# A change to a kernel

A Trainium2 kernel in raw Bass. Each change is traced through the code before it is run; then its result is given, and at the end why.

## The reference

~~~python
import numpy as np
import jax
import jax.numpy as jnp
def _softmax(x, axis=-1):
    return jax.nn.softmax(x, axis=axis)
def _gelu(x):
    return jax.nn.gelu(x, approximate=True)
def _silu(x):
    return jax.nn.silu(x)
def _sigmoid(x):
    return jax.nn.sigmoid(x)
def _layernorm(x, axis=-1, eps=1e-05):
    m = jnp.mean(x, axis=axis, keepdims=True)
    v = jnp.var(x, axis=axis, keepdims=True)
    return (x - m) / jnp.sqrt(v + eps)
def _scatter_add(tgt, idx, src, axis=0):
    return tgt.at[idx].add(src)
def _segment_sum(src, seg, n):
    return jax.ops.segment_sum(src, seg, n)
kernel_name = 'mk_adj_resnorm_d2_adj_r2_bc81e4'
def setup_inputs(seed: int=0):
    np.random.seed(seed)
    _w = jnp.asarray
    def _rec_inputs():
        import jax
        import jax.numpy as jnp
        _gk = jax.random.key(seed)
        x = -0.0005207 + 1.001 * jax.random.normal(jax.random.fold_in(_gk, 1), (8192, 128), jnp.float32)
        _a = jax.random.bernoulli(jax.random.fold_in(_gk, 2), 0.00195312, (8192, 8192))
        _a = jnp.logical_or(_a, jnp.swapaxes(_a, -1, -2))
        _a = jnp.logical_or(_a, jnp.eye(8192, dtype=bool))
        adj = _a.astype(jnp.int32)
        return (x, adj)
    x, adj = _rec_inputs()
    def _L0_gnn_setup():
        import jax, jax.numpy as jnp
        import numpy as np
        N = 4096
        D_IN = 128
        D_OUT = 128
        NEG_INF = -9000000000000000.0
        key = jax.random.key(seed)
        k1, k2, k3, k4 = jax.random.split(key, 4)
        node_features = jax.random.normal(k1, (N, D_IN), dtype=jnp.float32)
        adjacency_matrix = jax.random.randint(k2, (N, N), 0, 2, dtype=jnp.int32)
        W = jax.random.normal(k3, (D_OUT, D_IN), dtype=jnp.float32) / np.sqrt(D_IN)
        b_W = jnp.zeros((D_OUT,), dtype=jnp.float32)
        a_vec = jax.random.normal(k4, (2 * D_OUT,), dtype=jnp.float32) / np.sqrt(2 * D_OUT)
        b_a = jnp.zeros((1,), dtype=jnp.float32)
        return {'node_features': node_features, 'adjacency_matrix': adjacency_matrix, 'W': W, 'b_W': b_W, 'a_vec': a_vec, 'b_a': b_a}
    _L0_gnn_all = _L0_gnn_setup()
    _L0_gnn_in = {k: v for k, v in _L0_gnn_all.items() if k in ('W', 'b_W', 'a_vec', 'b_a')}
    del _L0_gnn_all
    def _L1_gnn_setup():
        import jax, jax.numpy as jnp
        import numpy as np
        N, IN_DIM, OUT_DIM = (4096, 128, 128)
        NEG_INF = -1000000000.0
        key = jax.random.key(seed)
        k1, k2, k3, k4 = jax.random.split(key, 4)
        X = jax.random.normal(k1, (N, IN_DIM), dtype=jnp.float32)
        A = jax.random.randint(k2, (N, N), 0, 2).astype(jnp.int32)
        W_fc = jax.random.normal(k3, (IN_DIM, OUT_DIM), dtype=jnp.float32) * (1.0 / np.sqrt(IN_DIM))
        b_fc = jnp.zeros((OUT_DIM,), dtype=jnp.float32)
        w_att = jax.random.normal(k4, (2 * OUT_DIM,), dtype=jnp.float32) * (1.0 / np.sqrt(2 * OUT_DIM))
        b_att = jnp.zeros((), dtype=jnp.float32)
        return {'X': X, 'A': A, 'W_fc': W_fc, 'b_fc': b_fc, 'w_att': w_att, 'b_att': b_att}
    _L1_gnn_all = _L1_gnn_setup()
    _L1_gnn_in = {k: v for k, v in _L1_gnn_all.items() if k in ('W_fc', 'b_fc', 'w_att', 'b_att')}
    del _L1_gnn_all
    return {'x': x, 'adj': adj, 'L0_gnn_W': _L0_gnn_in['W'], 'L0_gnn_b_W': _L0_gnn_in['b_W'], 'L0_gnn_a_vec': _L0_gnn_in['a_vec'], 'L0_gnn_b_a': _L0_gnn_in['b_a'], 'L1_gnn_W_fc': _L1_gnn_in['W_fc'], 'L1_gnn_b_fc': _L1_gnn_in['b_fc'], 'L1_gnn_w_att': _L1_gnn_in['w_att'], 'L1_gnn_b_att': _L1_gnn_in['b_att']}
def reference(x, adj, L0_gnn_W, L0_gnn_b_W, L0_gnn_a_vec, L0_gnn_b_a, L1_gnn_W_fc, L1_gnn_b_fc, L1_gnn_w_att, L1_gnn_b_att):
    import jax
    import jax.numpy as jnp
    def _L0_gnn_ref(node_features, adjacency_matrix, W, b_W, a_vec, b_a):
        import jax, jax.numpy as jnp
        import numpy as np
        N = 4096
        D_IN = 128
        D_OUT = 128
        NEG_INF = -9000000000000000.0
        h = node_features @ W.T + b_W
        a1, a2 = (a_vec[:D_OUT], a_vec[D_OUT:])
        e = (h @ a1)[:, None] + (h @ a2)[None, :] + b_a[0]
        e = jnp.where(e > 0, e, 0.2 * e)
        scores = jnp.where(adjacency_matrix > 0, e, jnp.float32(NEG_INF))
        attention = jax.nn.softmax(scores, axis=1)
        h_prime = attention @ h
        return h_prime
    def _L1_gnn_ref(X, A, W_fc, b_fc, w_att, b_att):
        import jax, jax.numpy as jnp
        import numpy as np
        N, IN_DIM, OUT_DIM = (4096, 128, 128)
        NEG_INF = -1000000000.0
        H = X @ W_fc + b_fc
        d = H.shape[1]
        s_src = H @ w_att[:d]
        s_dst = H @ w_att[d:]
        scores = s_src[:, None] + s_dst[None, :] + b_att
        scores = jnp.where(A > 0, scores, jnp.float32(NEG_INF))
        alpha = jax.nn.softmax(scores, axis=1)
        return alpha @ H
    x = _layernorm(x + _L0_gnn_ref(x, adj, L0_gnn_W, L0_gnn_b_W, L0_gnn_a_vec, L0_gnn_b_a), axis=-1)
    x = _layernorm(x + _L1_gnn_ref(x, adj, L1_gnn_W_fc, L1_gnn_b_fc, L1_gnn_w_att, L1_gnn_b_att), axis=-1)
    return x
_drawn_inputs = setup_inputs
def setup_inputs(seed=0):
    import zlib
    import numpy as np
    out = dict(_drawn_inputs(seed))
    spreads = {'L0_gnn_b_W': (0.0, 0.1), 'L1_gnn_b_fc': (0.0, 0.1)}
    factors = {}
    for name, (base, spread) in spreads.items():
        noise = np.random.default_rng([zlib.crc32(name.encode()), seed]).standard_normal(out[name].shape)
        drawn = base * np.exp(spread * noise) if base else spread * noise
        out[name] = jnp.asarray(drawn.astype(out[name].dtype))
    for name, factor in factors.items():
        out[name] = (out[name] * factor).astype(out[name].dtype)
    return out
~~~

## The kernel

This version passes the check below. Parts that the changes do not touch are left out, as marked.

~~~python
def build_two_layer_gat(nc, x, adj, w0, w0t, b0_col, b0, a12, ba, w1, b1, watt, packer, eye, out):
    import concourse.bass as bass
    from concourse import mybir
    from contextlib import ExitStack
    dt = mybir.dt
    F32, F16, F8, U8, U16, I32 = dt.float32, dt.float16, dt.float8e4, dt.uint8, dt.uint16, dt.int32
    ALU, ACT, AX = mybir.AluOpType, mybir.ActivationFunctionType, mybir.AxisListType
    MAX = bass.bass_isa.ReduceOp.max
    ds = bass.ds
    P = 128
    N, D = x.shape
    TILES = N // P
    QUARTERS = 4
    CH = N // QUARTERS
    JQ = CH // P
    JH = TILES // 2
    DIGITS = 4
    GROUP = P // DIGITS
    WORDS = GROUP // 2
    HALF = D + 1
    COLS = 2 * HALF
# ... lines 22 to 24 left out
    GJ = 8
    NG = TILES // GJ
    SLOPE = 0.2
    EPS = 1e-5
    LO = 2.0 ** 11
    TOP = 2.0 ** 25
# ... lines 31 to 43 left out
    with ctx:
# ... lines 45 to 48 left out
        def sem(name):
            return ctx.enter_context(nc.semaphore(name))
        s2_row = sb("s2_row", [P, N], F32)
        wts_pos = sb("wts_pos", [P, TILES, COLS], F16)
        wts_neg = sb("wts_neg", [P, TILES, COLS], F16)
        adj_in = sb("adj_in", [P, QUARTERS, CH], I32)
        h1_all = adj_in[:, :, :].rearrange("p q c -> p (q c)").bitcast(F32).rearrange("p (t d) -> p t d", d=D)
        present = sb("present", [P, QUARTERS, CH], U8)
        words_in = present[:, :, :].rearrange("p q c -> p (q c)").bitcast(U16).rearrange(
            "p (s w) -> p s w", w=TILES * WORDS)
        branch = sb("branch", [P, QUARTERS, CH], U8)
        words = sb("words", [P, 2, TILES, WORDS], U16)
        masks = sb("masks", [P, 2, 2, TILES, P], U8)
        h_all = wts_neg[:, :, :].rearrange("p t c -> p (t c)").bitcast(F32)[:, 0:TILES * D].rearrange(
            "p (t d) -> p t d", d=D)
        x_in = masks[:, 1].rearrange("p a t i -> p (a t i)").bitcast(F32)[:, 0:XSLOTS * XT * D].rearrange(
            "p (b k d) -> p b k d", b=XSLOTS, k=XT)
# ... lines 66 to 71 stand in the diff
        num = sb("num", [P, HALF], F32)
        guarded = sb("guarded", [P, HALF], F32)
# ... lines 74 to 89 left out
        dn = sb("dn", [P, 2, TILES, 2], F16)
        ba_sb = sb("ba_sb", [P, 1], F32)
        s12 = sb("s12", [P, TILES, 2], F32)
        s_dst = sb("s_dst", [P, TILES], F32)
        thr = sb("thr", [P, TILES], F32)
        zM = sb("zM", [P, TILES], F32)
        zlow = sb("zlow", [P, TILES], F32)
        alpha = sb("alpha", [P, TILES], F32)
        beta = sb("beta", [P, TILES], F32)
        v = sb("v", [P, 2, TILES], F32)
        vK = sb("vK", [P, 2, TILES], F32)
        vD = total[:, 0:2 * TILES].rearrange("p (k t) -> p k t", k=2)
        chunk_stats = sb("chunk_stats", [P, 2, CHUNKS], F32)
        hmax_t = sb("hmax_t", [P, TILES], F32)
        cst = sb("cst", [P, 10], F32)
        sig_bias = sb("sig_bias", [P, 1], F32)
# ... lines 106 to 111 left out
        veps = sb("veps", [P, 1], F32)
# ... lines 113 to 115 left out
        acc_ps = [(bank[0], bank[1]), (bank[2], bank[3])]
# ... lines 117 to 121 left out
        const_in, eye_in, later_in = sem("const_in"), sem("eye_in"), sem("later_in")
        dve_const = sem("dve_const")
        x_in_landed = [sem(f"x_in_landed{k}") for k in range(XSLOTS)]
        small_done, h_rhs_ready = sem("small_done"), sem("h_rhs_ready")
        xT_done, xT_copied = sem("xT_done"), sem("xT_copied")
        h_done, h_added, h_out = sem("h_done"), sem("h_added"), sem("h_out")
        s2_done, s2_copied = sem("s2_done"), sem("s2_copied")
        setup = sem("setup")
        hmax_in, hmax_out = sem("hmax_in"), sem("hmax_out")
        xsum_ready, hsum_done = sem("xsum_ready"), sem("hsum_done")
# ... lines 132 to 138 stand in the diff
        packed, words_made = sem("packed"), sem("words_made")
        words_stored = [sem("words_stored0"), sem("words_stored1")]
        masks_made, acc_done, acc_copied = sem("masks_made"), sem("acc_done"), sem("acc_copied")
        x_res_landed = [sem("x_res_landed0"), sem("x_res_landed1")]
        fold, stats_made, veps_made, rstd_made = sem("fold"), sem("stats_made"), sem("veps_made"), sem("rstd_made")
        x1_made, x1T_done, x1T_copied, h1_done = sem("x1_made"), sem("x1T_done"), sem("x1T_copied"), sem("h1_done")
        h1_biased, h1_made, hsum_added = sem("h1_biased"), sem("h1_made"), sem("hsum_added")
        xh_stored = [sem("xh_stored0"), sem("xh_stored1")]
# ... lines 147 to 152 stand in the diff
        fold1, stats1, veps1, rstd1, out_made = sem("fold1"), sem("stats1"), sem("veps1"), sem("rstd1"), sem("out_made")
        out_stored = [sem("out_stored0"), sem("out_stored1")]
        act_passed, dve_passed, pe_passed = sem("act_passed"), sem("dve_passed"), sem("pe_passed")
# ... lines 156 to 161 stand in the diff
                sp.dma_start(x_in[:, k], x_chunks[k]).then_inc(x_in_landed[k], 16)
            with sp.Fori(1, CHUNKS // XSLOTS) as u:
                for k in range(XSLOTS):
                    sp.wait_ge(xT_done, XSLOTS * u - XSLOTS + k + 1)
                    sp.dma_start(x_in[:, k], x_chunks[ds(XSLOTS * u + k, 1)].rearrange(
                        "o p k d -> p (o k) d")).then_inc(x_in_landed[k], 16)
            def feed(t):
                for q in range(QUARTERS):
                    sp.wait_ge(present_made, 4 * (t - 1) + q + 1)
                    sp.dma_start(adj_in[:, q, :], adj_v[ds(t, 1), :, q, :].rearrange(
                        "o p c -> p (o c)")).then_inc(adj_landed[q], 16)
            def residual(t, b, first=False):
                if not first:
                    sp.wait_ge(fold, STEPS0 * (t - 1))
# ... lines 176 to 204 left out
            sp.wait_ge(present_made, 4 * TILES)
            def load_h1(g):
# ... lines 207 to 219 stand in the diff
                sp.dma_start(words_in[:, b, :], row(words_dram, t)).then_inc(words_landed[b], 16)
            def load_x1(t, b, first=False):
                if first:
                    sp.wait_ge(fold, STEPS0 * (TILES - 1 + b))
                else:
                    sp.wait_ge(fold1, 7 * (t - 1))
                sp.dma_start(x_res[:, b, :], xh_dram[ds(t, 1), :, 0:D].rearrange(
                    "o p d -> p (o d)")).then_inc(x1_landed[b], 16)
# ... lines 228 to 235 stand in the diff
                sp.wait_ge(xh_stored[b], 16 * JH)
            load_h1(NG - 1)
            for t in range(2):
                load_x1(t, t, first=True)
# ... lines 240 to 255 left out
        def _(act):
# ... lines 257 to 275 left out
            def make_present(t, q, nth):
                act.wait_ge(adj_landed[q], 16 * t + 16)
                if nth:
                    act.wait_ge(edges_made, 4 * t - 4 + q + 1)
                act.sem_inc(act_passed, 1)
                nc.scalar.activation(present[:, q, :].bitcast(F8), adj_in[:, q, :], ACT.Sigmoid,
                                     bias=sig_bias[:, 0:1], scale=64.0, saturate=False).then_inc(present_made, 1)
            PAIRS = CHUNKS // 2
# ... lines 284 to 286 left out
            for q in range(QUARTERS):
                first, last = max(1, q * PAIRS // QUARTERS), (q + 1) * PAIRS // QUARTERS
                if first < last:
                    with act.Fori(first, last) as u:
# ... lines 291 to 293 left out
                act.dma_start(adj_in[:, q, :], adj_v[0, :, q, :]).then_inc(adj_landed[q], 16)
                if q:
# ... lines 296 to 306 stand in the diff
                    act.wait_ge(masks_made, t - 1)
                    act.wait_ge(words_stored[b], 16 * free)
# ... lines 309 to 314 stand in the diff
                    act.wait_ge(fold, STEPS0 * (t - 2) + 1 if not isinstance(t, int) or t > 1 else 1)
                nc.scalar.mul(acc[:, b, 0:COLS], acc_ps[b][0][:, 0:COLS], alpha[:, ds(t, 1)])
                nc.scalar.mul(acc[:, b, COLS:2 * COLS], acc_ps[b][1][:, 0:COLS], beta[:, ds(t, 1)]).then_inc(
                    acc_copied, 1)
            def copy_x1T(t):
                act.wait_ge(x1T_done, t + 1)
# ... lines 321 to 342 stand in the diff
            for q in range(QUARTERS):
                make_present(3, q, 1)
            copy_x1T(0)
            def iteration(t, b, free, last=False, older=True):
                copy_acc(t - 1, 1 - b, older)
                if not last:
                    make_present(t + 2, 0, 1)
                copy_words(t + 1, 1 - b, 0, free)
                if not last:
                    make_present(t + 2, 1, 1)
                copy_words(t + 1, 1 - b, 1, free)
                copy_x1T(t - 1)
                if not last:
                    make_present(t + 2, 2, 1)
                    make_present(t + 2, 3, 1)
# ... lines 358 to 362 left out
            iteration(TILES - 3, 1, JH - 1)
            iteration(TILES - 2, 0, JH - 1, last=True)
            copy_acc(TILES - 2, 0)
            copy_x1T(TILES - 2)
            copy_acc(TILES - 1, 1)
# ... lines 368 to 377 stand in the diff
                    act.wait_ge(fold1, 7 * (t - 2) + 1)
                nc.scalar.copy(acc[:, b, 0:COLS], acc_ps[b][0][:, 0:COLS]).then_inc(acc1_copied, 1)
            copy_acc1(0, 0, older=False)
            copy_acc1(1, 1, older=False)
            with act.Fori(1, JH) as u:
# ... lines 383 to 385 left out
        def _(dve):
# ... lines 387 to 405 left out
            def make_branch(t, q, older=True):
                if older:
                    dve.wait_ge(packed, 4 * t - 4 + q + 1)
                nc.vector.tensor_scalar(branch[:, q, :], s2_row[:, q * CH:(q + 1) * CH],
                                        thr[:, ds(t, 1)], NEG_BYTE, ALU.is_gt, ALU.add).then_inc(
                    branch_made, 1)
            def make_edges(t, q):
                dve.wait_ge(branch_made, 4 * t + q + 1)
                dve.wait_ge(present_made, 4 * t + q + 1)
                nc.vector.tensor_tensor(branch[:, q, :].bitcast(U16), branch[:, q, :].bitcast(U16),
                                        present[:, q, :].bitcast(U16), ALU.bitwise_and).then_inc(edges_made, 1)
# ... lines 417 to 452 left out
            nc.vector.tensor_copy(zM[:, :], alpha[:, :]).then_inc(exp_in, 1)
            def scales(layer_done):
                step(nc.vector.tensor_scalar(cst[:, 5:6], cst[:, 1:2], 1e-30, None, ALU.max))
                step(nc.vector.tensor_scalar(cst[:, 5:6].bitcast(I32), cst[:, 5:6].bitcast(I32), 0x7F800000,
                                             None, ALU.bitwise_and))
# ... lines 458 to 496 stand in the diff
                    left = 6 - 2 * k - odd
                    last = nc.vector.tensor_scalar(
                        to[:, :, WORDS * k:WORDS * (k + 1)], src, abs(left), MASK,
                        ALU.logical_shift_left if left >= 0 else ALU.logical_shift_right, ALU.bitwise_and)
                return last
            def make_masks(t, b, older=True):
                dve.wait_ge(words_made, 2 * t + 2)
                if older:
# ... lines 505 to 510 stand in the diff
                def chained(ins):
                    n[0] += 1
                    ins.then_inc(done, 1)
                    dve.wait_ge(done, count * t + n[0])
                dve.wait_ge(copied, t + 1)
                src = acc[:, b, 0:COLS]
                if two_branches:
                    chained(nc.vector.tensor_tensor(total[:, :], acc[:, b, 0:COLS], acc[:, b, COLS:2 * COLS], ALU.add))
                    src = total[:, :]
# ... lines 520 to 532 left out
            def normalise(t, b, ready, made, stored, nth):
                dve.wait_ge(ready, t + 1)
                if nth is not None:
                    dve.wait_ge(stored, nth)
                nc.vector.tensor_scalar(xh[:, b, 0:D], pre[:, b, :], mv[:, b, 0:1], rstd[:, b:b + 1],
                                        ALU.subtract, ALU.mult).then_inc(made, 1)
            def finish_h1(t, b, older=True):
# ... lines 540 to 542 left out
                nc.vector.tensor_tensor(xh[:, b, D:2 * D], h1_ps[:, 0:D], b1_row[:, :], ALU.add).then_inc(h1_biased, 1)
                dve.wait_ge(h1_biased, t + 1)
                nc.vector.scalar_tensor_tensor(num[:, 0:D], xh[:, b, D:2 * D], 1.0, wdst_row[:, :], ALU.mult,
# ... lines 546 to 583 stand in the diff
                normalise(t - 1, 1 - b, rstd_made, x1_made, xh_stored[1 - b],
# ... lines 585 to 595 stand in the diff
            finish_h1(TILES - 1, 1)
            dve.wait_ge(h1_made, TILES)
            nc.vector.tensor_reduce(cst[:, 0:1], s_dst[:, :], AX.X, ALU.max)
            nc.vector.tensor_reduce(cst[:, 1:2], hmax_t[:, :], AX.X, ALU.max).then_inc(max1_in, 1)
            dve.wait_ge(max1_out, 1)
# ... lines 601 to 634 stand in the diff
            iteration1(2, 0, 1, 32, older=False)
            with dve.Fori(0, (TILES - 4) // 2) as u:
                for k in range(2):
                    iteration1(2 * u + k + 3, 1 - k, u + 2, 16 * u + 48)
            iteration1(TILES - 1, 1, JH, None, last=True)
            iteration1(TILES, 0, JH, None, last=True)
        @block.gpsimd
        def _(pool):
# ... lines 643 to 655 stand in the diff
                pool.wait_ge(veps_s, t + 1)
                nc.gpsimd.tensor_tensor(rstd[:, b:b + 1], veps[:, :], minus_half[:, :], ALU.pow).then_inc(done, 1)
            def add_h(t, b):
                pool.wait_ge(h1_made, t + 1)
                nc.gpsimd.tensor_tensor(hsum[:, :], hsum[:, :], xh[:, b, D:2 * D], ALU.add).then_inc(hsum_added, 1)
# ... lines 661 to 668 left out
            inverse_std(TILES - 1, 1, stats_made, veps_made, rstd_made)
            add_h(TILES - 2, 0)
# ... lines 671 to 676 stand in the diff
        @block.tensor
        def _(pe):
# ... lines 679 to 685 left out
            def transpose_x(c, k, nth, older=True):
                pe.wait_ge(x_in_landed[k], nth)
                if older:
                    pe.wait_ge(xT_copied, c - 1)
                for i in range(XT):
                    last = nc.tensor.transpose(xT_ps[k % 2][:, i * P:(i + 1) * P], x_in[:, k, i, :], eye_sb[:, :])
                last.then_inc(xT_done, 1)
            def make_h(c, b, older=True):
# ... lines 694 to 696 left out
                for i in range(XT):
                    last = nc.tensor.matmul(h_ps(b)[:, i // 2, i % 2, :], xT_sb[:, b, i * P:(i + 1) * P], h_rhs[:, :],
# ... lines 699 to 715 left out
            def pack(t, q, older=True):
                pe.wait_ge(edges_made, 4 * t + q + 1)
                if older:
                    pe.wait_ge(words_made, 2 * t - 2 + q // 2 + 1)
                pe.sem_inc(pe_passed, 1)
                for j in range(JQ * q, JQ * (q + 1)):
                    at = WORDS * (j % JH)
                    last = nc.tensor.matmul(pack_ps[j // JH][:, at:at + WORDS],
                                            branch[:, q, P * (j % JQ):P * (j % JQ) + P].bitcast(F8),
                                            packer_sb[:, :], start=True, stop=True)
                last.then_inc(packed, 1)
            def multiply(t, b, jobs=()):
# ... lines 728 to 730 left out
                for j in range(TILES):
                    n, j = j, TILES - 1 - j
                    for kind, wts in ((1, wts_neg), (0, wts_pos)):
                        last = nc.tensor.matmul(acc_ps[b][kind][:, 0:COLS], masks[:, b, kind, j, :].bitcast(F8),
# ... lines 735 to 738 left out
                last.then_inc(acc_done, 1)
            def transpose_x1(t, b):
                pe.wait_ge(x1_made, t + 1)
                nc.tensor.transpose(x1T_ps[:, 0:P], xh[:, b, 0:D], eye_sb[:, :]).then_inc(x1T_done, 1)
            def make_h1(t, older=True):
                pe.wait_ge(x1T_copied, t + 1)
                if older:
# ... lines 746 to 756 stand in the diff
            for q in range(QUARTERS):
                pack(0, q, older=False)
# ... lines 759 to 765 stand in the diff
                        last = nc.tensor.matmul(acc_ps[t][kind][:, 0:COLS], masks[:, t, kind, j, :].bitcast(F8),
                                                wts[:, j, :], start=(j == TILES - 1), stop=(j == 0))
# ... lines 768 to 775 stand in the diff
                if n == early:
                    pe.wait_ge(masks_made, 2)
                    for m in range(early):
# ... lines 779 to 788 stand in the diff
                    iteration(2 * u + k + 3, 1 - k)
            iteration(TILES - 1, 1, last=True)
            transpose_x1(TILES - 1, 1)
            make_h1(TILES - 1)
# ... lines 793 to 812 stand in the diff
           L1_gnn_b_att):
    import ml_dtypes
# ... lines 815 to 835 left out
~~~

## The check

Each version is built for the chip and then run in the instruction-level simulator with its race detector on. The run must end, and the outputs must be finite and agree with the reference within bounds. A version can fail by a data race, a semaphore race, a deadlock, NaN or inf, wrong values, a read of memory that it has not written, or a refusal by the build. The simulator fills memory that was never written with NaN and refuses most reads of bytes that still belong to an earlier tile.

## Change 1, to the kernel above

~~~diff
--- before.py
+++ after.py
@@ -66,6 +66,10 @@
         scratch = sb("scratch", [P, 2, GJ * D], F32)
         xT_sb = scratch[:, :, 0:XC]
         acc = sb("acc", [P, 2, 2 * COLS], F32)
+        slots1 = [wts_neg[:, :, :].rearrange("p t c -> p (t c)").bitcast(F32)[:, g * GJ * D:(g + 1) * GJ * D]
+                  for g in range(NG)]
+        slots = [scratch[:, 0, :], scratch[:, 1, :],
+                 acc[:, :, :].rearrange("p b c -> p (b c)")[:, 0:GJ * D]]
         x_res = sb("x_res", [P, 2, D], F32)
         xh = sb("xh", [P, 2, 2 * D], F32)
         total = sb("total", [P, COLS], F32)
@@ -132,7 +136,7 @@
         exp_in, exp_out = sem("exp_in"), sem("exp_out")
         y_pos, y_neg = sem("y_pos"), sem("y_neg")
         hi_pos, hi_neg = sem("hi_pos"), sem("hi_neg")
-        lo_pos, lo_neg = sem("lo_pos"), sem("lo_neg")
+        lo_pos, left_neg, lo_neg = sem("lo_pos"), sem("left_neg"), sem("lo_neg")
         den_step = sem("den_step")
         adj_landed = [sem(f"adj_landed{q}") for q in range(QUARTERS)]
         present_made, branch_made, edges_made = sem("present_made"), sem("branch_made"), sem("edges_made")
@@ -147,6 +151,7 @@
         h1_in = [sem(f"h1_in{g}") for g in range(NG)]
         max1_in, max1_out = sem("max1_in"), sem("max1_out")
         y1, hi1, lo1 = sem("y1"), sem("hi1"), sem("lo1")
+        y1_pool, left1, lo1_pool = sem("y1_pool"), sem("left1"), sem("lo1_pool")
         words_landed = [sem("words_landed0"), sem("words_landed1")]
         any_made, masks1_made, acc1_done, acc1_copied = sem("any_made"), sem("masks1_made"), sem("acc1_done"), sem("acc1_copied")
         x1_landed = [sem("x1_landed0"), sem("x1_landed1")]
@@ -156,6 +161,33 @@
         block = ctx.enter_context(nc.Block())
         CONSTS = 6
         LATER = 4
+        def product(engine, slot, vkind, g, src):
+            return engine.tensor_tensor(
+                slot.rearrange("p (j d) -> p j d", d=D), src[:, GJ * g:GJ * (g + 1), :],
+                vK[:, vkind, GJ * g:GJ * (g + 1)].unsqueeze(2).to_broadcast([P, GJ, D]), ALU.mult)
+        def denominator_columns(engine, wts, vkind, g):
+            return engine.tensor_copy(wts[:, GJ * g:GJ * (g + 1), :].rearrange("p j (s c) -> p j s c", s=2)[:, :, :, D],
+                                      dn[:, vkind, GJ * g:GJ * (g + 1), :])
+        def high_half(wts, slot, g, scale):
+            return nc.scalar.mul(wts[:, GJ * g:GJ * (g + 1), 0:D], slot.rearrange("p (j d) -> p j d", d=D), scale)
+        def low_half(wts, slot, g):
+            denominator_columns(nc.vector, wts, 0, g)
+            return nc.vector.scalar_tensor_tensor(
+                wts[:, GJ * g:GJ * (g + 1), HALF:HALF + D], wts[:, GJ * g:GJ * (g + 1), 0:D], -LO,
+                slot.rearrange("p (j d) -> p j d", d=D), ALU.mult, ALU.add)
+        def left_over(wts, slot, g):
+            blocks = slot.rearrange("p (j d) -> p j d", d=D)
+            return nc.gpsimd.tensor_tensor(blocks, blocks, wts[:, GJ * g:GJ * (g + 1), 0:D], ALU.subtract)
+        def low_from_left_over(wts, slot, g):
+            return nc.scalar.mul(wts[:, GJ * g:GJ * (g + 1), HALF:HALF + D], slot.rearrange("p (j d) -> p j d", d=D), LO)
+        early = NG // 2
+        def pieces_of(n):
+            tile, n = 1 + n // early, n % early
+            return [(tile, q) for q in range(QUARTERS * n // early, QUARTERS * (n + 1) // early) if tile >= 1]
+        pool_groups = [g for g in range(NG) if g % 3 == 2 or g == NG - 1]
+        dve_groups = [g for g in range(NG) if g not in pool_groups]
+        def mask1(t, b):
+            return masks[:, 1 if isinstance(t, int) and t in (2, 3) else 0, b]
         @block.sync
         def _(sp):
             for k in range(XSLOTS):
@@ -207,13 +239,6 @@
                 sp.dma_start(h1_all[:, GJ * g:GJ * (g + 1), :],
                              xh_dram[GJ * g:GJ * (g + 1), :, D:2 * D].rearrange("t p d -> p t d")).then_inc(
                     h1_in[g], 16)
-            sp.wait_ge(xh_stored[0], 16 * (JH - 1))
-            sp.wait_ge(xh_stored[1], 16 * (JH - 1))
-            for g in range(NG - 1):
-                load_h1(g)
-            for b in range(2):
-                sp.wait_ge(words_stored[b], 16 * JH)
-            sp.wait_ge(edges_made, 4 * TILES)
             def load_words(t, b, first=False):
                 if not first:
                     sp.wait_ge(any_made, t - 1)
@@ -228,8 +253,15 @@
             def store_out(t, b):
                 sp.wait_ge(out_made, t + 1)
                 sp.dma_start(row(out_tiles, t), xh[:, b, 0:D]).then_inc(out_stored[b], 16)
+            for b in range(2):
+                sp.wait_ge(words_stored[b], 16 * JH)
+            sp.wait_ge(edges_made, 4 * TILES)
             for t in range(2):
                 load_words(t, t, first=True)
+            sp.wait_ge(xh_stored[0], 16 * (JH - 1))
+            sp.wait_ge(xh_stored[1], 16 * (JH - 1))
+            for g in range(NG - 1):
+                load_h1(g)
             for t in range(TILES - 2, TILES):
                 store_xh(t, t % 2)
             for b in range(2):
@@ -296,11 +328,6 @@
                     make_present(0, q - 1, 0)
             copy_s2(CHUNKS - 1, 1)
             make_present(0, QUARTERS - 1, 0)
-            act.wait_ge(exp_in, 1)
-            nc.scalar.activation(v[:, 0, :], s12[:, :, 1], ACT.Exp, bias=cst[:, 3:4])
-            nc.scalar.activation(v[:, 1, :], s12[:, :, 1], ACT.Exp, bias=cst[:, 4:5], scale=SLOPE)
-            nc.scalar.activation(alpha[:, :], zM[:, :], ACT.Exp)
-            nc.scalar.activation(beta[:, :], zlow[:, :], ACT.Exp).then_inc(exp_out, 1)
             def copy_words(t, b, half, free=None):
                 act.wait_ge(packed, 4 * t + 2 * half + 2)
                 if free is not None:
@@ -309,6 +336,14 @@
                 nc.scalar.copy(words[:, b, half * JH:(half + 1) * JH, :],
                                pack_ps[half][:, 0:JH * WORDS].rearrange("p (j w) -> p j w", w=WORDS)).then_inc(
                     words_made, 1)
+            copy_words(0, 0, 0)
+            nc.scalar.activation(veps[:, :], sig_bias[:, 0:1], ACT.Exp)
+            copy_words(0, 0, 1)
+            act.wait_ge(exp_in, 1)
+            nc.scalar.activation(v[:, 0, :], s12[:, :, 1], ACT.Exp, bias=cst[:, 3:4])
+            nc.scalar.activation(v[:, 1, :], s12[:, :, 1], ACT.Exp, bias=cst[:, 4:5], scale=SLOPE)
+            nc.scalar.activation(alpha[:, :], zM[:, :], ACT.Exp)
+            nc.scalar.activation(beta[:, :], zlow[:, :], ACT.Exp).then_inc(exp_out, 1)
             def copy_acc(t, b, older=True):
                 act.wait_ge(acc_done, t + 1)
                 if older:
@@ -321,22 +356,23 @@
                 nc.scalar.copy(x1T_sb[:, :], x1T_ps[:, 0:P]).then_inc(x1T_copied, 1)
             def hi_halves(n):
                 g = NG - 1 - n
-                for made, kind, wts, done in ((y_pos, 0, wts_pos, hi_pos), (y_neg, 1, wts_neg, hi_neg)):
-                    act.wait_ge(made, n + 1)
-                    nc.scalar.mul(wts[:, GJ * g:GJ * (g + 1), 0:D],
-                                  scratch[:, kind, :].rearrange("p (j d) -> p j d", d=D), 1.0 / LO).then_inc(done, 1)
-            def quarters(n):
-                return range(QUARTERS * n // early, QUARTERS * (n + 1) // early)
-            early = NG // 2
-            copy_words(0, 0, 0)
-            copy_words(0, 0, 1)
+                act.wait_ge(y_pos, n + 1)
+                act.wait_ge(y_neg, n + 1)
+                high_half(wts_neg, slots[1 + n % 2], g, 1.0).then_inc(hi_neg, 1)
+                high_half(wts_pos, slots[0], g, 1.0 / LO).then_inc(hi_pos, 1)
+            def lo_half(n):
+                act.wait_ge(left_neg, n + 1)
+                low_from_left_over(wts_neg, slots[1 + n % 2], NG - 1 - n).then_inc(lo_neg, 1)
             for n in range(NG):
+                hi_halves(n)
+                if n:
+                    lo_half(n - 1)
                 if n == early:
                     copy_words(1, 1, 0)
                     copy_words(1, 1, 1)
-                hi_halves(n)
-                for q in quarters(n % early):
-                    make_present(1 + n // early, q, 1)
+                for tile, q in pieces_of(n):
+                    make_present(tile, q, 1)
+            lo_half(NG - 1)
             copy_words(2, 0, 0, 1)
             copy_words(2, 0, 1, 1)
             copy_acc(0, 0, older=False)
@@ -368,10 +404,19 @@
             copy_x1T(TILES - 1)
             act.wait_ge(max1_out, 3)
             nc.scalar.activation(v[:, 0, :], s_dst[:, :], ACT.Exp, bias=cst[:, 3:4]).then_inc(exp_out, 1)
+            def lo_half1(g):
+                act.wait_ge(left1, pool_groups.index(g) + 1)
+                low_from_left_over(wts_pos, slots1[g], g).then_inc(lo1_pool, 1)
             for g in range(NG):
-                act.wait_ge(y1, g + 1)
-                nc.scalar.mul(wts_pos[:, GJ * g:GJ * (g + 1), 0:D],
-                              scratch[:, g % 2, :].rearrange("p (j d) -> p j d", d=D), 1.0 / LO).then_inc(hi1, 1)
+                if g in pool_groups:
+                    act.wait_ge(y1_pool, pool_groups.index(g) + 1)
+                    high_half(wts_pos, slots1[g], g, 1.0).then_inc(hi1, 1)
+                else:
+                    act.wait_ge(y1, dve_groups.index(g) + 1)
+                    high_half(wts_pos, slots1[g], g, 1.0 / LO).then_inc(hi1, 1)
+                if g - 1 in pool_groups:
+                    lo_half1(g - 1)
+            lo_half1(NG - 1)
             def copy_acc1(t, b, older=True):
                 act.wait_ge(acc1_done, t + 1)
                 if older:
@@ -458,39 +503,32 @@
                 step(nc.vector.reciprocal(cst[:, 6:7], cst[:, 5:6]))
                 nc.vector.tensor_scalar(cst[:, 8:9], cst[:, 6:7], 1.0 / N, None, ALU.mult)
                 step(nc.vector.tensor_scalar(cst[:, 7:8], cst[:, 6:7], TOP, None, ALU.mult))
+            def scaled_v(kinds):
+                for kind in range(2):
+                    vkind = kind if kind in kinds else 0
+                    if kind:
+                        nc.vector.tensor_scalar(vK[:, 1, :], v[:, vkind, :], cst[:, 7:8], 1.0 / LO, ALU.mult, ALU.mult)
+                    else:
+                        nc.vector.tensor_scalar(vK[:, 0, :], v[:, 0, :], cst[:, 7:8], None, ALU.mult)
+                for kind in kinds:
+                    nc.vector.tensor_scalar(vD[:, kind, :], v[:, kind, :], TOP, None, ALU.mult).then_inc(den_step, 1)
+                den_steps[0] += len(kinds)
+                dve.wait_ge(den_step, den_steps[0])
             def denominators(kinds):
                 for kind in kinds:
-                    nc.vector.tensor_scalar(vK[:, kind, :], v[:, kind, :], cst[:, 7:8], None, ALU.mult)
-                    nc.vector.tensor_scalar(vD[:, kind, :], v[:, kind, :], TOP, None, ALU.mult).then_inc(den_step, 1)
+                    nc.vector.tensor_scalar(dn[:, kind, :, 0], vD[:, kind, :], 1.0 / LO, None, ALU.mult).then_inc(den_step, 1)
                 dve.wait_ge(den_step, den_steps[0] + len(kinds))
-                for kind in kinds:
-                    nc.vector.tensor_scalar(dn[:, kind, :, 0], vD[:, kind, :], 1.0 / LO, None, ALU.mult).then_inc(den_step, 1)
-                dve.wait_ge(den_step, den_steps[0] + 2 * len(kinds))
                 for kind in kinds:
                     nc.vector.scalar_tensor_tensor(dn[:, kind, :, 1], dn[:, kind, :, 0], -LO, vD[:, kind, :],
                                                    ALU.mult, ALU.add).then_inc(den_step, 1)
-                den_steps[0] += 3 * len(kinds)
+                den_steps[0] += 2 * len(kinds)
                 dve.wait_ge(den_step, den_steps[0])
-            den_steps = [0]
-            scales(0)
-            dve.wait_ge(exp_out, 1)
-            denominators((0, 1))
-            def product(kind, vkind, g, src):
-                return nc.vector.tensor_tensor(
-                    scratch[:, kind, :].rearrange("p (j d) -> p j d", d=D), src[:, GJ * g:GJ * (g + 1), :],
-                    vK[:, vkind, GJ * g:GJ * (g + 1)].unsqueeze(2).to_broadcast([P, GJ, D]), ALU.mult)
-            def low_half(wts, kind, dkind, g):
-                nc.vector.tensor_copy(wts[:, GJ * g:GJ * (g + 1), :].rearrange("p j (s c) -> p j s c", s=2)[:, :, :, D],
-                                      dn[:, dkind, GJ * g:GJ * (g + 1), :])
-                return nc.vector.scalar_tensor_tensor(
-                    wts[:, GJ * g:GJ * (g + 1), HALF:HALF + D], wts[:, GJ * g:GJ * (g + 1), 0:D], -LO,
-                    scratch[:, kind, :].rearrange("p (j d) -> p j d", d=D), ALU.mult, ALU.add)
-            def pieces(t):
-                make_branch(t, 0)
-                for q in range(1, QUARTERS):
+            def pieces(t, first=0, last=QUARTERS):
+                make_branch(t, first)
+                for q in range(first + 1, last):
                     make_branch(t, q)
                     make_edges(t, q - 1)
-                make_edges(t, QUARTERS - 1)
+                make_edges(t, last - 1)
             def unpack(src, dst, odd):
                 to = dst.bitcast(U16)
                 for k in range(DIGITS):
@@ -505,6 +543,12 @@
                     dve.wait_ge(acc_done, t - 1)
                 unpack(words[:, b], masks[:, b, 1], 0)
                 unpack(words[:, b], masks[:, b, 0], 1).then_inc(masks_made, 1)
+            den_steps = [0]
+            scales(0)
+            make_masks(0, 0, older=False)
+            dve.wait_ge(exp_out, 1)
+            scaled_v((0, 1))
+            denominators((0, 1))
             def fold_tile(done, t, b, two_branches, copied, landed, nth, stats):
                 n = [0]
                 count = STEPS0 if two_branches else STEPS0 - 1
@@ -546,38 +590,35 @@
                                                ALU.mult, accum_out=s_dst[:, ds(t, 1)])
                 nc.vector.tensor_reduce(hmax_t[:, ds(t, 1)], xh[:, b, D:2 * D], AX.X, ALU.max,
                                         apply_absolute_value=True).then_inc(h1_made, 1)
-            early = NG // 2
             for n in range(NG):
                 g = NG - 1 - n
                 if n >= 1:
                     dve.wait_ge(lo_pos, n)
-                product(0, 0, g, h_all).then_inc(y_pos, 1)
+                product(nc.vector, slots[0], 0, g, h_all).then_inc(y_pos, 1)
                 if n == 0:
                     nc.vector.tensor_scalar(rep[:, :], ones[:, :], cst[:, 2:3], None, ALU.mult).then_inc(xsum_ready, 1)
-                    make_masks(0, 0, older=False)
-                tile, first = 1 + n // early, n % early
-                qs = range(QUARTERS * first // early, QUARTERS * (first + 1) // early)
-                for q in qs:
-                    make_branch(tile, q)
-                for kind, wts, hi, made, lo in ((0, wts_pos, hi_pos, y_pos, lo_pos), (1, wts_neg, hi_neg, y_neg, lo_neg)):
-                    dve.wait_ge(made, n + 1)
-                    dve.wait_ge(hi, n + 1)
-                    low_half(wts, kind, kind, g).then_inc(lo, 1)
+                for piece in pieces_of(n - 1):
+                    make_edges(*piece)
+                for piece in pieces_of(n):
+                    make_branch(*piece)
+                dve.wait_ge(hi_pos, n + 1)
+                low_half(wts_pos, slots[0], g).then_inc(lo_pos, 1)
                 if n == early:
                     make_masks(1, 1, older=False)
-                for q in qs:
-                    make_edges(tile, q)
+            for piece in pieces_of(NG - 1):
+                make_edges(*piece)
             dve.wait_ge(hsum_done, 1)
             nc.vector.memset(mean_row[:, D:HALF], 1.0)
             step(nc.vector.scalar_tensor_tensor(mean_row[:, 0:D], small_ps[:, 0:D], 1.0 / N, b0_row[:, :],
                                                 ALU.mult, ALU.add))
             step(nc.vector.tensor_scalar(mean_row[:, 0:D], mean_row[:, 0:D], cst[:, 6:7], None, ALU.mult))
             make_masks(2, 0)
+            pieces(3, 0, QUARTERS // 2)
             fold_tile(fold, 0, 0, True, acc_copied, x_res_landed[0], 16, stats_made)
             normalise(0, 0, rstd_made, x1_made, xh_stored[0], None)
-            def iteration(t, b, nth, last=False):
+            def iteration(t, b, nth, first_piece=0, last=False):
                 if not last:
-                    pieces(t + 1)
+                    pieces(t + 1, first_piece)
                 fold_tile(fold, t - 1, 1 - b, True, acc_copied, x_res_landed[1 - b], 16 * nth, stats_made)
                 if not isinstance(t, int) or t >= 2:
                     finish_h1(t - 2, b, older=not isinstance(t, int) or t >= 3)
@@ -585,11 +626,24 @@
                           None if isinstance(t, int) and t < 3 else 16 * (nth - 1))
                 if not last:
                     make_masks(t + 1, 1 - b)
-            iteration(2, 0, 1)
+            iteration(2, 0, 1, QUARTERS // 2)
             with dve.Fori(0, (TILES - 4) // 2) as u:
                 for k in range(2):
                     iteration(2 * u + k + 3, 1 - k, u + 2)
             iteration(TILES - 1, 1, JH, last=True)
+            def make_masks1(t, b, older=True, nth=None):
+                dve.wait_ge(words_landed[b], nth)
+                flat = words[:, b].rearrange("p t w -> p (t w)")
+                nc.vector.scalar_tensor_tensor(flat, words_in[:, b, :], 1, words_in[:, b, :],
+                                               ALU.logical_shift_right, ALU.bitwise_or).then_inc(any_made, 1)
+                dve.wait_ge(any_made, t + 1)
+                if older:
+                    dve.wait_ge(acc1_done, t - 1)
+                elif t < 2:
+                    dve.wait_ge(acc_done, TILES - 1)
+                unpack(words[:, b], mask1(t, b), 0).then_inc(masks1_made, 1)
+            make_masks1(0, 0, older=False, nth=16)
+            make_masks1(1, 1, older=False, nth=16)
             fold_tile(fold, TILES - 1, 1, True, acc_copied, x_res_landed[1], 16 * JH, stats_made)
             finish_h1(TILES - 2, 0)
             normalise(TILES - 1, 1, rstd_made, x1_made, xh_stored[1], 16 * (JH - 1))
@@ -601,34 +655,23 @@
             nc.vector.tensor_scalar(cst[:, 3:4], cst[:, 0:1], -1.0, None, ALU.mult).then_inc(max1_out, 2)
             scales(1)
             dve.wait_ge(exp_out, 2)
-            denominators((0,))
-            dve.wait_ge(acc_done, TILES)
-            def make_masks1(t, b, older=True, nth=None):
-                dve.wait_ge(words_landed[b], nth)
-                flat = words[:, b].rearrange("p t w -> p (t w)")
-                nc.vector.scalar_tensor_tensor(flat, words_in[:, b, :], 1, words_in[:, b, :],
-                                               ALU.logical_shift_right, ALU.bitwise_or).then_inc(any_made, 1)
-                dve.wait_ge(any_made, t + 1)
-                if older:
-                    dve.wait_ge(acc1_done, t - 1)
-                unpack(words[:, b], masks[:, b, 0], 0).then_inc(masks1_made, 1)
-            make_masks1(0, 0, older=False, nth=16)
-            for g in range(NG):
+            scaled_v((0,))
+            def low1(g):
+                dve.wait_ge(hi1, g + 1)
+                low_half(wts_pos, slots1[g], g).then_inc(lo1, 1)
+            for n, g in enumerate(dve_groups):
                 dve.wait_ge(h1_in[g], 16)
-                if g >= 2:
-                    dve.wait_ge(lo1, g - 1)
-                product(g % 2, 0, g, h1_all).then_inc(y1, 1)
-                if g >= 1:
-                    dve.wait_ge(hi1, g)
-                    low_half(wts_pos, (g - 1) % 2, 0, g - 1).then_inc(lo1, 1)
-            dve.wait_ge(hi1, NG)
-            low_half(wts_pos, (NG - 1) % 2, 0, NG - 1).then_inc(lo1, 1)
+                product(nc.vector, slots1[g], 0, g, h1_all).then_inc(y1, 1)
+                if n == 0:
+                    denominators((0,))
+                if n:
+                    low1(dve_groups[n - 1])
+            low1(dve_groups[-1])
             dve.wait_ge(hsum_done, 2)
             nc.vector.tensor_scalar(mean_row[:, 0:D], h1_ps[:, 0:D], cst[:, 8:9], None, ALU.mult)
-            make_masks1(1, 1, older=False, nth=16)
             def iteration1(t, b, nth, nth_w, last=False, older=True):
                 if not last:
-                    make_masks1(t + 1, 1 - b, nth=nth_w)
+                    make_masks1(t + 1, 1 - b, older=not isinstance(t, int) or t > 2, nth=nth_w)
                 fold_tile(fold1, t - 1, 1 - b, False, acc1_copied, x1_landed[1 - b], 16 * nth, stats1)
                 normalise(t - 1, 1 - b, rstd1, out_made, out_stored[1 - b], 16 * (nth - 1) if older else None)
             iteration1(1, 1, 1, 32, older=False)
@@ -643,13 +686,18 @@
             pool.wait_ge(hmax_in, 1)
             nc.gpsimd.partition_all_reduce(cst[:, 0:2], cst[:, 0:2], P, MAX).then_inc(hmax_out, 1)
             pool.wait_ge(den_step, 6)
+            def subtract_neg(n):
+                g = NG - 1 - n
+                pool.wait_ge(hi_neg, n + 1)
+                denominator_columns(nc.gpsimd, wts_neg, 1, g)
+                left_over(wts_neg, slots[1 + n % 2], g).then_inc(left_neg, 1)
             for n in range(NG):
-                g = NG - 1 - n
-                if n >= 1:
-                    pool.wait_ge(lo_neg, n)
-                nc.gpsimd.tensor_tensor(
-                    scratch[:, 1, :].rearrange("p (j d) -> p j d", d=D), h_all[:, GJ * g:GJ * (g + 1), :],
-                    vK[:, 1, GJ * g:GJ * (g + 1)].unsqueeze(2).to_broadcast([P, GJ, D]), ALU.mult).then_inc(y_neg, 1)
+                if n >= 2:
+                    pool.wait_ge(lo_neg, n - 1)
+                product(nc.gpsimd, slots[1 + n % 2], 1, NG - 1 - n, h_all).then_inc(y_neg, 1)
+                if n:
+                    subtract_neg(n - 1)
+            subtract_neg(NG - 1)
             def inverse_std(t, b, made, veps_s, done):
                 pool.wait_ge(made, t + 1)
                 nc.gpsimd.tensor_tensor(veps[:, :], mv[:, b, 1:2], eps[:, :], ALU.add).then_inc(veps_s, 1)
@@ -671,6 +719,20 @@
             add_h(TILES - 1, 1)
             pool.wait_ge(max1_in, 1)
             nc.gpsimd.partition_all_reduce(cst[:, 0:2], cst[:, 0:2], P, MAX).then_inc(max1_out, 1)
+            pool.wait_ge(den_step, 7)
+            def subtract1(n):
+                g = pool_groups[n]
+                pool.wait_ge(hi1, g + 1)
+                denominator_columns(nc.gpsimd, wts_pos, 0, g)
+                left_over(wts_pos, slots1[g], g).then_inc(left1, 1)
+            for n, g in enumerate(pool_groups):
+                pool.wait_ge(h1_in[g], 16)
+                product(nc.gpsimd, slots1[g], 1, g, h1_all).then_inc(y1_pool, 1)
+                if n == 1:
+                    pool.wait_ge(den_step, 9)
+                if n:
+                    subtract1(n - 1)
+            subtract1(len(pool_groups) - 1)
             with pool.Fori(0, JH) as u:
                 for b in range(2):
                     inverse_std(2 * u + b, b, stats1, veps1, rstd1)
@@ -746,11 +808,15 @@
                     pe.wait_ge(h1_made, t)
                 nc.tensor.matmul(h1_ps[:, 0:D], x1T_sb[:, :], w1_sb[:, :], start=True, stop=True).then_inc(h1_done, 1)
             def iteration(t, b, first=False, last=False):
-                jobs = [(48, lambda: transpose_x1(t - 1, 1 - b)), (60, lambda: make_h1(t - 1))]
+                at, pack_at = (48, 60), [8 * (q + 1) + 2 for q in range(QUARTERS)]
                 if first:
-                    jobs += [(30, lambda: transpose_x1(t - 2, b)), (42, lambda: make_h1(t - 2, older=False))]
+                    at, pack_at = (58, 62), [14, 22, 46, 54]
+                    jobs = [(44, lambda: transpose_x1(t - 2, b)), (50, lambda: make_h1(t - 2, older=False))]
+                else:
+                    jobs = []
+                jobs += [(at[0], lambda: transpose_x1(t - 1, 1 - b)), (at[1], lambda: make_h1(t - 1))]
                 if not last:
-                    jobs += [(8 * (q + 1) + 2, lambda q=q: pack(t + 1, q)) for q in range(QUARTERS)]
+                    jobs += [(pack_at[q], lambda q=q: pack(t + 1, q)) for q in range(QUARTERS)]
                 multiply(t, b, jobs)
             pe.wait_ge(later_in, 16 * LATER)
             pe.wait_ge(h_out, CHUNKS)
@@ -759,7 +825,6 @@
             pe.wait_ge(s2_copied, CHUNKS)
             pe.wait_ge(xsum_ready, 1)
             nc.tensor.matmul(small_ps[:, 0:D], rep[:, :], h_rhs[:, 0:D], start=True, stop=True).then_inc(hsum_done, 1)
-            early = NG // 2
             def share(t, n):
                 for j in range(TILES - 1 - GJ * n, TILES - 1 - GJ * (n + 1), -1):
                     for kind, wts in ((1, wts_neg), (0, wts_pos)):
@@ -768,8 +833,13 @@
                 return last
             pe.wait_ge(masks_made, 1)
             for n in range(NG):
+                for piece in pieces_of(n - 1):
+                    pack(*piece)
                 pe.wait_ge(lo_pos, n + 1)
                 pe.wait_ge(lo_neg, n + 1)
+                if n == NG - 1:
+                    for piece in pieces_of(n):
+                        pack(*piece)
                 done = share(0, n)
                 if n == NG - 1:
                     done.then_inc(acc_done, 1)
@@ -779,10 +849,7 @@
                         share(1, m)
                 if n >= early:
                     done = share(1, n)
-                    if n == NG - 1:
-                        done.then_inc(acc_done, 1)
-                for q in range(QUARTERS * (n % early) // early, QUARTERS * (n % early + 1) // early):
-                    pack(1 + n // early, q)
+            done.then_inc(acc_done, 1)
             iteration(2, 0, first=True)
             with pe.Fori(0, (TILES - 4) // 2) as u:
                 for k in range(2):
@@ -793,20 +860,29 @@
             pe.wait_ge(hsum_added, TILES)
             pe.wait_ge(h1_made, TILES)
             nc.tensor.matmul(h1_ps[:, 0:D], ones[:, :], hsum[:, :], start=True, stop=True).then_inc(hsum_done, 1)
-            def multiply1(t, b, older=True, weights=False):
+            pe.wait_ge(masks1_made, 2)
+            for g in range(NG):
+                if g in pool_groups:
+                    pe.wait_ge(lo1_pool, pool_groups.index(g) + 1)
+                else:
+                    pe.wait_ge(lo1, dve_groups.index(g) + 1)
+                for b in range(2):
+                    for j in range(GJ * g, GJ * (g + 1)):
+                        done = nc.tensor.matmul(acc_ps[b][0][:, 0:COLS], mask1(b, b)[:, j, :].bitcast(F8),
+                                                wts_pos[:, j, :], start=(j == 0), stop=(j == TILES - 1))
+                    if g == NG - 1:
+                        done.then_inc(acc1_done, 1)
+            def multiply1(t, b):
                 pe.wait_ge(masks1_made, t + 1)
-                if older:
-                    pe.wait_ge(acc1_copied, t - 1)
+                pe.wait_ge(acc1_copied, t - 1)
                 pe.sem_inc(pe_passed, 1)
                 for j in range(TILES):
-                    if weights and j % GJ == 0:
-                        pe.wait_ge(lo1, j // GJ + 1)
-                    last = nc.tensor.matmul(acc_ps[b][0][:, 0:COLS], masks[:, b, 0, j, :].bitcast(F8),
+                    last = nc.tensor.matmul(acc_ps[b][0][:, 0:COLS], mask1(t, b)[:, j, :].bitcast(F8),
                                             wts_pos[:, j, :], start=(j == 0), stop=(j == TILES - 1))
                 last.then_inc(acc1_done, 1)
-            multiply1(0, 0, older=False, weights=True)
-            multiply1(1, 1, older=False)
-            with pe.Fori(1, JH) as u:
+            multiply1(2, 0)
+            multiply1(3, 1)
+            with pe.Fori(2, JH) as u:
                 for b in range(2):
                     multiply1(2 * u + b, b)
 def kernel(x, adj, L0_gnn_W, L0_gnn_b_W, L0_gnn_a_vec, L0_gnn_b_a, L1_gnn_W_fc, L1_gnn_b_fc, L1_gnn_w_att,
~~~

### Trace

1. The diff in order.
- `slots1` views `wts_neg` as F32 slots; `slots` is two `scratch` slots plus `acc`.
- New semaphores: `left_neg`, `y1_pool`, `left1`, `lo1_pool`.
- Shared helpers `product`, `high_half`, `low_half`, `left_over`, `pieces_of`, `pool_groups`, `dve_groups`, `mask1`.
- SP: words loads move ahead of the h1 loads.
- ACT: `copy_words(0)` and a dummy Exp into `veps` come before the exponentials; the `hi_halves`/`lo_half` loop and the layer 1 loop change.
- DVE: `scaled_v` is split from `denominators`; `make_masks(0)` is earlier, the low half is for pos only, half of `pieces(3)` comes before fold 0, and `make_masks1(0/1)` come before the last fold.
- Pool: neg left-overs, and layer 1 groups.
- PE: pack positions and interleaved layer 1 tiles 0 and 1.

2. Slots. `acc` holds 2*516 = 1032 F32 per partition and the slot takes 1024. `wts_neg` holds 64*258*2 = 33024 bytes and `slots1` takes 8*4096 = 32768. Both fit. No `sb` is added.

3. Does writing `wts_neg` destroy `h_all` too early? Group g of `wts_neg` covers bytes 4128g to 4128g+4128; `h_all` group g covers 4096g to 4096g+4096. With g descending, a write touches h groups g and g+1 only. ACT waits for both `y_pos` n+1 and `y_neg` n+1 before `high_half(wts_neg, ...)`, and Pool's `denominator_columns` follows `hi_neg` n+1. Both products of g and g+1 are finished by then.

4. Slot reuse in layer 0. Pool's product n writes `slots[1 + n % 2]` after `lo_neg` n-1, which means the low half of n-2 is done. At n=2 that is `lo_neg` 1. At n=7 it is 6. DVE's product n follows `lo_pos` n, and that low half followed `hi_pos`. Pool's in-place `left_over` reads its own product: y_neg, ACT, hi_neg orders it. `copy_acc(0)` reuses `acc` on ACT after `lo_half(7)`, which waited for `left_neg` 8.

5. `den_step`. Layer 0: `scaled_v` gives 2, `denominators` 4 then 6; Pool's old wait for 6 still means everything. Layer 1: `scaled_v((0,))` gives 7, the two later steps 8 and 9. Pool waits for 7 before reading `vK[:, 1]` and for 9 before `dn`. In layer 1 `vK[:, 1]` comes from `v[:, 0]` (`vkind` 0) with 1/LO. `vD` lies in `total`, and no fold runs between its write and its read.

6. Values. The Pool path stores hi = f16(y/LO), the left-over in fp32, then times LO. The DVE path stores slot - LO*hi. These are the same two halves. Pool touches only SBUF operands; its ops are elementwise.

7. Layer 0 waits by hand; NG=8, early=4. `pieces_of(-1)` has tile 0 and is empty; n=0..3 give (1,q), n=4..7 give (2,q).
 - n=0: ACT needs y_pos 1 and y_neg 1, then makes present(1,0) (edges_made 1, from tile 0).
 - n=1: DVE edge (1,0) needs present_made 5; PE pack(1,0) follows share(0,0), which needs lo_neg 1 from ACT's n=1.
 - n=4: ACT does hi(4) and lo(3), then `copy_words(1)` needs packed 8. PE packs (1,3) after share(0,3), whose lo_neg 4 is that lo(3). Its edges_made 8 comes from DVE at n=4, before DVE waits on hi_pos 5 or words_made 4. No cycle.
 - n=7: PE packs (2,2), waits for lo 8, then packs (2,3), whose edge DVE makes after its loop. `acc_done` goes 1, then 2.

8. `pieces(3, 0, 2)` before fold 0 needs present_made 13 and 14. ACT makes these after `copy_acc(0)`, before `copy_x1T(0)`. On PE, pack(3,0) and pack(3,1) at 14 and 22 precede the transpose at 44; edges 15 and 16 come from DVE's `iteration(2)` before pack 46 and 54 are needed. make_h1(0) at 50, finish_h1(0), x1_made 2, transpose at 58, copy_x1T(1), make_h1(1) at 62: each follows its source. ACT's `copy_words(3,1,1)` needs packed 16, from position 54, before `copy_x1T(1)`. Whether SP's prologue feeds tile 3 ahead of anything waiting on `fold` is in left-out lines; a small risk stays.

9. Early `make_masks(0)` on DVE waits for words_made 2. ACT copies them before waiting `exp_in`, and PE packs tile 0 ahead of `xsum_ready`. DVE's tile 0 edges are in left-out lines, but the old code already had none after this point. The dummy Exp writes `veps`; exp_out, den_step 6 and Pool's wait order it before Pool's first write.

10. Layer 1 masks. Tiles 0 and 1 go to `masks[:, 0, 0]` and `masks[:, 0, 1]`, the old buffer 0, last read by tile 62; the `elif t < 2` wait for acc_done 63 covers this, while PE may still read buffer 1 for tile 63. Tiles 2 and 3 go to `masks[:, 1, b]`, written after DVE waited acc_copied 64. Tile 4 returns to `masks[:, 0, 0]` after acc1_done 3, though 1 would do. PE uses integers 2 and 3 and starts its Fori at tile 4, so both sides agree.

11. The removed `dve.wait_ge(acc_done, TILES)`: does it expose `wts_neg` or `wts_pos`? The last `fold_tile` waits acc_copied 64, which ACT gives after acc_done 64. Pool's write follows den_step 7, later still. Closed.

12. Words. SP waits both `words_stored` and edges_made 256 before filling `words_in` over `present`; DVE writes `words` only after landing. `load_h1` keeps its xh_stored waits, and present_made 256 still guards `adj_in`. The waits on `words_stored`, edges_made 256 and present_made 256 need nothing from `make_masks1`.

13. Layer 1 groups: pool [2,5,7], dve [0,1,3,4,6]. ACT raises hi1 in g order. At g=3 it takes y1 3, then `lo_half1(2)` needs left1 1: Pool has done products 2 and 5 and needs hi1 3 and den_step 9, both available. `low1(3)` needs hi1 4, raised before that. `lo_half1(5)` needs left1 2 after product 7, whose load follows the last xh stores and depends on none of this. PE picks lo1 or lo1_pool by the same indices.

14. PE's interleaved groups use bank 0 and bank 2. The Trainium skill's PSUM page says that a first matmul clears bits over its own bank and quadrants only, so the sums stay apart. Both banks were copied out before DVE's layer 1 products. `multiply1(2)` waits acc1_copied 1, `multiply1(3)` waits 2.

15. Weighing: no printed line gives a fault. The riskiest new access is mask tiles 0 and 1 written while tile 63 is multiplied, closed by `dve.wait_ge(acc_done, TILES - 1)` and the buffer split. Next is `wts_neg` over `h_all`, closed by ACT's paired y waits. The forecast is a pass, with leftover risk in the unseen SP prologue.

Verdict before the run: it passes the check (chance of passing: 82 in 100).

### Result

The version passed the check.

## Why change 1 passed

A near version produced NaN or inf:

~~~text
NonfiniteError: wts_neg has 16384 nonfinite elements, 49.6124031007752%
~~~

From that version to this one (the hunks that bear on the fault; 6 others are left out):

~~~diff
--- before.py
+++ after.py
@@ -167,15 +166,19 @@
                 slot.rearrange("p (j d) -> p j d", d=D), src[:, GJ * g:GJ * (g + 1), :],
                 vK[:, vkind, GJ * g:GJ * (g + 1)].unsqueeze(2).to_broadcast([P, GJ, D]), ALU.mult)
-        def low_half(engine, wts, slot, vkind, g, pool_step=None):
-            engine.tensor_copy(wts[:, GJ * g:GJ * (g + 1), :].rearrange("p j (s c) -> p j s c", s=2)[:, :, :, D],
-                               dn[:, vkind, GJ * g:GJ * (g + 1), :])
+        def denominator_columns(engine, wts, vkind, g):
+            return engine.tensor_copy(wts[:, GJ * g:GJ * (g + 1), :].rearrange("p j (s c) -> p j s c", s=2)[:, :, :, D],
+                                      dn[:, vkind, GJ * g:GJ * (g + 1), :])
+        def high_half(wts, slot, g, scale):
+            return nc.scalar.mul(wts[:, GJ * g:GJ * (g + 1), 0:D], slot.rearrange("p (j d) -> p j d", d=D), scale)
+        def low_half(wts, slot, g):
+            denominator_columns(nc.vector, wts, 0, g)
+            return nc.vector.scalar_tensor_tensor(
+                wts[:, GJ * g:GJ * (g + 1), HALF:HALF + D], wts[:, GJ * g:GJ * (g + 1), 0:D], -LO,
+                slot.rearrange("p (j d) -> p j d", d=D), ALU.mult, ALU.add)
+        def left_over(wts, slot, g):
             blocks = slot.rearrange("p (j d) -> p j d", d=D)
-            if pool_step is None:
-                return engine.scalar_tensor_tensor(
-                    wts[:, GJ * g:GJ * (g + 1), HALF:HALF + D], wts[:, GJ * g:GJ * (g + 1), 0:D], -LO,
-                    blocks, ALU.mult, ALU.add)
-            engine.tensor_tensor(blocks, blocks, wts[:, GJ * g:GJ * (g + 1), 0:D], ALU.subtract).then_inc(lo_step, 1)
-            engine.wait_ge(lo_step, pool_step)
-            return engine.tensor_scalar(wts[:, GJ * g:GJ * (g + 1), HALF:HALF + D], blocks, LO, None, ALU.mult)
+            return nc.gpsimd.tensor_tensor(blocks, blocks, wts[:, GJ * g:GJ * (g + 1), 0:D], ALU.subtract)
+        def low_from_left_over(wts, slot, g):
+            return nc.scalar.mul(wts[:, GJ * g:GJ * (g + 1), HALF:HALF + D], slot.rearrange("p (j d) -> p j d", d=D), LO)
         early = NG // 2
         def pieces_of(n):
@@ -355,10 +358,14 @@
                 g = NG - 1 - n
                 act.wait_ge(y_pos, n + 1)
-                for made, slot, wts, done in ((y_neg, 1 + n % 2, wts_neg, hi_neg), (y_pos, 0, wts_pos, hi_pos)):
-                    act.wait_ge(made, n + 1)
-                    nc.scalar.mul(wts[:, GJ * g:GJ * (g + 1), 0:D],
-                                  slots[slot].rearrange("p (j d) -> p j d", d=D), 1.0 / LO).then_inc(done, 1)
+                act.wait_ge(y_neg, n + 1)
+                high_half(wts_neg, slots[1 + n % 2], g, 1.0).then_inc(hi_neg, 1)
+                high_half(wts_pos, slots[0], g, 1.0 / LO).then_inc(hi_pos, 1)
+            def lo_half(n):
+                act.wait_ge(left_neg, n + 1)
+                low_from_left_over(wts_neg, slots[1 + n % 2], NG - 1 - n).then_inc(lo_neg, 1)
             for n in range(NG):
                 hi_halves(n)
+                if n:
+                    lo_half(n - 1)
                 if n == early:
                     copy_words(1, 1, 0)
@@ -366,4 +373,5 @@
                 for tile, q in pieces_of(n):
                     make_present(tile, q, 1)
+            lo_half(NG - 1)
             copy_words(2, 0, 0, 1)
             copy_words(2, 0, 1, 1)
@@ -397,11 +405,17 @@
             act.wait_ge(max1_out, 3)
             nc.scalar.activation(v[:, 0, :], s_dst[:, :], ACT.Exp, bias=cst[:, 3:4]).then_inc(exp_out, 1)
+            def lo_half1(g):
+                act.wait_ge(left1, pool_groups.index(g) + 1)
+                low_from_left_over(wts_pos, slots1[g], g).then_inc(lo1_pool, 1)
             for g in range(NG):
                 if g in pool_groups:
                     act.wait_ge(y1_pool, pool_groups.index(g) + 1)
+                    high_half(wts_pos, slots1[g], g, 1.0).then_inc(hi1, 1)
                 else:
                     act.wait_ge(y1, dve_groups.index(g) + 1)
-                nc.scalar.mul(wts_pos[:, GJ * g:GJ * (g + 1), 0:D],
-                              slots1[g].rearrange("p (j d) -> p j d", d=D), 1.0 / LO).then_inc(hi1, 1)
+                    high_half(wts_pos, slots1[g], g, 1.0 / LO).then_inc(hi1, 1)
+                if g - 1 in pool_groups:
+                    lo_half1(g - 1)
+            lo_half1(NG - 1)
             def copy_acc1(t, b, older=True):
                 act.wait_ge(acc1_done, t + 1)
@@ -640,5 +659,5 @@
             def low1(g):
                 dve.wait_ge(hi1, g + 1)
-                low_half(nc.vector, wts_pos, slots1[g], 0, g).then_inc(lo1, 1)
+                low_half(wts_pos, slots1[g], g).then_inc(lo1, 1)
             for n, g in enumerate(dve_groups):
                 dve.wait_ge(h1_in[g], 16)
@@ -676,6 +697,6 @@
                 product(nc.gpsimd, slots[1 + n % 2], 1, NG - 1 - n, h_all).then_inc(y_neg, 1)
                 if n:
-                    low_neg(n - 1)
-            low_neg(NG - 1)
+                    subtract_neg(n - 1)
+            subtract_neg(NG - 1)
             def inverse_std(t, b, made, veps_s, done):
                 pool.wait_ge(made, t + 1)
~~~

The easiest place to break is the negative half, where Pool forms a plain difference. `left_over` subtracts with no factor, and `low_from_left_over` multiplies by LO. That is right only if the slot already holds y/LO. The new `scaled_v` ensures it with `v[:, vkind, :], cst[:, 7:8], 1.0 / LO`, and ACT takes the high half with scale 1.0. The difference is then only f16 rounding, and LO times it stays small.

The near version stored the slot divided by 2048 as the high half. It then subtracted that from the slot, which leaves about the slot itself, and multiplied the result by 2048. Its line that fills `vK` is not among the printed hunks; its scale of 1.0 / LO in ACT implies that the slot held the unscaled y. With TOP = 2^25 and the exponent-masked scale, |y| lies below 2^26, and anything above about 32 overflows f16. One `wts_neg[:, j, :]` operand is 128 x 258 = 33024 elements; 16384 = 128 x 128 is 49.61% of it, exactly one half-block. The message does not name the half; by the arithmetic it is likely the low one, since the high half stays below 2^15.

The rule is the code's own arithmetic with f16's range. In layer 1 the near version's ACT loop also used 1.0 / LO for the Pool groups. Its Pool lines there are not printed, so that they took the same wrong path is inferred; the reported failure is in `wts_neg`, the layer 0 weights. There `vK[:, 1]` built from `v[:, 0]`, with `product(..., 1, g, h1_all)`, carries the same correction. The DVE path keeps unscaled y, because its formula has `-LO` inside.

On a chip. No chip run of this version is shown, and a pass in the simulator leaves that open.

The trace in hindsight. The forecast was right. Step 6, on the facts of step 5, reached the deciding point: a high half f16(y/LO), a left-over, then times LO. It did not quote the scale 1.0 in `high_half`, nor test what an unscaled slot would give in f16, and step 15 ranked other accesses as riskiest. Step 8 left the SP prologue open, and step 9 the tile 0 edges; both rested on left-out lines. The pass settles them for the simulator, as it does the slot reuse in step 4 and the waits in steps 7 and 13.

To carry over. When a fused `-LO` multiply-add is split into a plain subtraction and a later multiply, check that both subtraction operands carry the same scale, and bound the final product against the f16 output.
